# A change to a kernel

A Trainium2 kernel in raw Bass. Each change is traced through the code before it is run; then its result is given, and at the end why.

## The inputs

From the reference program:

~~~python
kernel_name = 'mk_xattn_seq_d1_seqx_r2_d3dc25'
_drawn_inputs = setup_inputs
def setup_inputs(seed: int=0):
    np.random.seed(seed)
    _w = jnp.asarray
    def _rec_inputs():
        import jax
        import jax.numpy as jnp
        _rk = jax.random.key(seed)
        x = -0.0003929 + 0.9999 * jax.random.normal(jax.random.fold_in(_rk, 1), (8, 512, 1024), jnp.float32)
        _lenS = 512 - jax.random.randint(jax.random.fold_in(_rk, 7), (8,), 0, max(1, 512 // 4) + 1, jnp.int32)
        _lenS2 = 512 - jax.random.randint(jax.random.fold_in(_rk, 8), (8,), 0, max(1, 512 // 4) + 1, jnp.int32)
        _ctx_2048P = jax.random.normal(jax.random.fold_in(_rk, 11), (8, 16, 1024), jnp.float32)
        _ctx_2048c = jax.random.dirichlet(jax.random.fold_in(_rk, 511), 0.3 * jnp.ones((16,), jnp.float32), (8, 512))
        _ctx_2048t = jnp.einsum('bsk,bkd->bsd', _ctx_2048c, _ctx_2048P)
        _ctx_2048t = _ctx_2048t * jax.lax.rsqrt(jnp.mean(jnp.square(_ctx_2048t)) + 1e-12) * 0.953939
        ctx_2048 = 2.81802e-05 + 1.00001 * (_ctx_2048t + 0.3 * jax.random.normal(jax.random.fold_in(_rk, 611), (8, 512, 1024), jnp.float32))
        return (x, ctx_2048)
    x, ctx_2048 = _rec_inputs()
    def _L0_xattn_setup():
        import jax, jax.numpy as jnp
        import numpy as np
        B, C1, C2, N = (8, 512, 512, 1024)
        D = C2 // 8
        key = jax.random.key(seed)
        ks = jax.random.split(key, 8)
        s1 = 1.0 / np.sqrt(C1)
        s2 = 1.0 / np.sqrt(C2)
        return {'x1': jax.random.normal(ks[0], (B, C1, N), jnp.float32), 'x2': jax.random.normal(ks[1], (B, C2, N), jnp.float32), 'Wq': jax.random.uniform(ks[2], (D, C1), jnp.float32, -s1, s1), 'bq': jax.random.uniform(ks[3], (D,), jnp.float32, -s1, s1), 'Wk': jax.random.uniform(ks[4], (D, C2), jnp.float32, -s2, s2), 'bk': jax.random.uniform(ks[5], (D,), jnp.float32, -s2, s2), 'Wv': jax.random.uniform(ks[6], (C1, C2), jnp.float32, -s2, s2), 'bv': jax.random.uniform(ks[7], (C1,), jnp.float32, -s2, s2)}
    _L0_xattn_all = _L0_xattn_setup()
    _L0_xattn_in = {k: v for k, v in _L0_xattn_all.items() if k in ('Wq', 'bq', 'Wk', 'bk', 'Wv', 'bv')}
    del _L0_xattn_all
    return {'x': x, 'ctx_2048': ctx_2048, 'L0_xattn_Wq': _L0_xattn_in['Wq'], 'L0_xattn_bq': _L0_xattn_in['bq'], 'L0_xattn_Wk': _L0_xattn_in['Wk'], 'L0_xattn_bk': _L0_xattn_in['bk'], 'L0_xattn_Wv': _L0_xattn_in['Wv'], 'L0_xattn_bv': _L0_xattn_in['bv']}
def setup_inputs(seed=0):
    import zlib
    import numpy as np
    out = dict(_drawn_inputs(seed))
    spreads = {}
    factors = {'L0_xattn_bq': 2.746, 'L0_xattn_bk': 8.0}
    for name, (base, spread) in spreads.items():
        noise = np.random.default_rng([zlib.crc32(name.encode()), seed]).standard_normal(out[name].shape)
        drawn = base * np.exp(spread * noise) if base else spread * noise
        out[name] = jnp.asarray(drawn.astype(out[name].dtype))
    for name, factor in factors.items():
        out[name] = (out[name] * factor).astype(out[name].dtype)
    return out
~~~

## The kernel

This version passes the check below. Parts that the changes do not touch are left out, as marked.

~~~python
from contextlib import ExitStack
import concourse.bass as bass
from concourse import mybir
F32 = mybir.dt.float32
F32R = mybir.dt.float32r
ACT = mybir.ActivationFunctionType
ALU = mybir.AluOpType
AX_X = mybir.AxisListType.X
B, C, N, D = 8, 512, 1024, 64
P = 128
KT = C // P
CT = C // P
MT = N // P
HALVES = 2
NH = N // HALVES
NT = NH // P
ST = HALVES * NT
OG = HALVES * CT
ACC = MT + OG
BANKS = 4
OUTS = 4
WARM = 4
WARM_COLS = 256
Q = 32
NQ = P // Q
PAIRS = MT // 2
DVE_PAIRS = PAIRS // 2 + PAIRS
MOVED = NQ * NQ * 16
V_BANK0 = (0, 1, 2, 3, 0, 1, 0, 1)
Q_BANK = 3
V_BANK = (0, 1, 0, 1, 3, 0, 2, 1)
V_SIDE = (2, 3, 2)
V_ROWS = 3
ROWS_FROM = {2: 3, 3: 0}
FIRST_ROWS = 5
LAST_MS = 2
QH = NH // 2
HEAD = KT * P * N
TAIL = KT * P * NH
WKQ = P * C
def build(nc, x1_d, x2_d, bq_d, bk_d, bv_d, front_d, out_d):
    head_d = front_d[0:HEAD].rearrange("(k p n) -> k p n", k=KT, p=P)
    wkq_d = front_d[HEAD:HEAD + WKQ].rearrange("(p n) -> p n", p=P)
    tail_d = front_d[HEAD + WKQ:HEAD + WKQ + TAIL].rearrange("(j p n) -> j p n", j=KT // 2, p=P)
    with ExitStack() as ctx:
        def sb(name, shape, dt):
            return ctx.enter_context(nc.sbuf_tensor(name, shape, dt))
        def psum(name, shape):
            return ctx.enter_context(nc.psum_tensor(name, shape, F32))
        def sem(name):
            return ctx.enter_context(nc.semaphore(name))
        stage1 = sb("stage1", [P, KT, N], F32)
        stage2 = sb("stage2", [P, KT, N], F32)
        xs_hi = sb("xs_hi", [P, KT, N], F32R)
        xs_lo = sb("xs_lo", [P, KT, N], F32R)
        vt_hi = sb("vt_hi", [P, MT, C], F32R)
        vt_lo = sb("vt_lo", [P, MT, C], F32R)
# ... lines 58 to 68 left out
        full = sums[0:D, :]
        cross = sums[D:2 * D, :]
        o_sb = sb("o_sb", [P, OUTS, NH], F32)
        wv_hi = sb("wv_hi", [P, KT, C], F32R)
        wv_lo = sb("wv_lo", [P, KT, C], F32R)
        wq_s = sb("wq_s", [P, KT, P], F32R)
        wk_s = sb("wk_s", [P, KT, P], F32R)
        ident = sb("ident", [P, P], F32)
        bias_q = sb("bias_q", [D, 1], F32)
        bias_k = sb("bias_k", [D, 1], F32)
        bias_v = sb("bias_v", [P, CT], F32)
        negmax = sb("negmax", [P, ST], F32)
        rowsum = sb("rowsum", [P, ST], F32)
        inv = sb("inv", [P, ST], F32)
        pt_rows = pt_raw[:].rearrange("p i m r -> p m i r")
        raw = pt_raw[:].rearrange("p i m r -> p (i m r)")
        heads = raw.rearrange("p (k n) -> p k n", k=KT)
        head_raw = heads[:, :, 0:NH]
        wv_raw = heads[:, :, NH:N]
        tail_raw = stage2[:, 0:KT // 2, :].rearrange("p j (i n) -> p (j i) n", i=2)
        wk_raw = v_sum[:, 0:KT * D].rearrange("p (k d) -> p k d", d=D)
        wq_raw = v_sum[:, KT * D:2 * KT * D].rearrange("p (k d) -> p k d", d=D)
        probs0 = blocks[:].rearrange("p j m t r -> p (j m t r)").rearrange("p (t n) -> p t n", t=NT)
        probs1 = raw.rearrange("p (t n) -> p t n", t=NT)
        x0_hi = pt_hi[:].rearrange("p (k a) n -> p k (a n)", k=KT)
        x0_lo = pt_lo[:].rearrange("p (k a) n -> p k (a n)", k=KT)
        acc_ps = psum("acc_ps", [P, BANKS, NH])
        s_ps = psum("s_ps", [P, 2, 2, NH])
        s_wkq = sem("s_wkq")
        s_bk = sem("s_bk")
        s_bqv = sem("s_bqv")
        s_in1 = [sem(f"s_in1_{k}") for k in range(KT)]
        s_in2 = [sem(f"s_in2_{k}") for k in range(KT)]
# ... lines 102 to 107 left out
        s_headhi0 = sem("s_headhi0")
# ... lines 109 to 122 left out
        s_wkhi = sem("s_wkhi")
        s_wklo = sem("s_wklo")
        s_wqhi = sem("s_wqhi")
        s_wqlo = sem("s_wqlo")
        s_wvhi = sem("s_wvhi")
# ... lines 128 to 132 left out
        s_x2lo_e = sem("s_x2lo_e")
        s_x2lo_o = sem("s_x2lo_o")
        s_q = sem("s_q")
        s_k = sem("s_k")
        s_qcross = sem("s_qcross")
        s_kcross = sem("s_kcross")
        s_qsum = sem("s_qsum")
        s_ksum = sem("s_ksum")
        s_qhi = sem("s_qhi")
        s_qlo = sem("s_qlo")
# ... lines 143 to 162 left out
        s_acc = sem("s_acc")
        s_qdup_b = sem("s_qdup_b")
        s_side0 = sem("s_side0")
        s_side0_out = sem("s_side0_out")
        s_last = sem("s_last")
        s_end = sem("s_end")
        block = ctx.enter_context(nc.Block())
        def first_probs(t):
            return probs0[:, t, :] if t < NT else probs1[:, t - NT, :]
        def t_banks(t):
            return acc_ps[:, 2:4, :] if t < 2 else s_ps[:, t % 2, :, :]
        def turned(t):
            return t_banks(t).rearrange("p a (m r) -> p (a m) r", r=Q)
        def pt_tile(pt, t):
            return pt.rearrange("p m (i t r) -> p t (m i) r", i=NQ, t=NT)[:, t, :, :]
        def turned_blocks(i):
            return blocks[:, :, :, i, :].rearrange("p j m r -> p m j r")
        def pair(pt, j):
            return pt[:, 2 * j:2 * j + 2, :].rearrange("p m (i r) -> p m i r", r=P)
        def by_rows(x, h):
            return x[:, h * NH:(h + 1) * NH].rearrange("p (i t r) -> p t i r", i=NQ, t=NT)
        def tiles(x, h):
            return x[:, h * NH:(h + 1) * NH].rearrange("p (t i r) -> p t i r", i=NQ, t=NT)
        def out_bank(c, first):
            return (c + 2) % BANKS if first else c
        def out_side(c, first):
            return (out_bank(c, first) + 2) % BANKS
        def half_of(b, h):
            return b * HALVES + h
        @block.sync
        def _(sp):
            def load_x1(b, k):
                sp.dma_start(stage1[:, k, :], x1_d[b, k * P:(k + 1) * P, :]).then_inc(s_in1[k], 16)
            def load_x2(b, k):
                sp.dma_start(stage2[:, k, :], x2_d[b, k * P:(k + 1) * P, :]).then_inc(s_in2[k], 16)
            def residual(b, h, c):
                sp.dma_start(o_sb[:, c, :],
                             x1_d[b, c * P:(c + 1) * P, h * NH:(h + 1) * NH]).then_inc(s_res[c], 16)
            def next_residual(b, h, c):
                sp.wait_ge(s_out[c], half_of(b, h) * 16)
                residual(b, h, c)
            def store(b, h, c):
                sp.wait_ge(s_acc, b * ACC + BANKS + MT + h * CT + c + 1)
                sp.dma_start(out_d[b, c * P:(c + 1) * P, h * NH:(h + 1) * NH],
                             o_sb[:, c, :]).then_inc(s_out[c], 16)
            def store_halves(b, c):
                for i in range(2):
                    sp.wait_ge(s_end, i + 1)
                    sp.dma_start(out_d[b, c * P:(c + 1) * P, NH + i * QH:NH + (i + 1) * QH],
                                 o_sb[:, c, i * QH:(i + 1) * QH]).then_inc(s_out[c], 16)
            def move(b, h):
                sp.wait_ge(s_blk, half_of(b, h) * NT + NT)
                for step in range(NQ):
                    for i in range(NQ):
                        j = (i + step) % NQ
                        sp.dma_start(pt_raw[j * Q:(j + 1) * Q, i, :, :],
                                     blocks[i * Q:(i + 1) * Q, j, :, :, :].rearrange("p m t r -> p m (t r)")
                                     ).then_inc(s_moved, 16)
            def next_x1(b, k):
                sp.wait_ge((s_x1lo_e, s_x1lo_o)[k % 2], b * 2 - 2 + k // 2 + 1)
                load_x1(b, k)
            def next_x2(b, k):
                sp.wait_ge((s_x2lo_e, s_x2lo_o)[k % 2], b * 2 - 2 + k // 2 + 1)
                load_x2(b, k)
            def batch(b, last):
                nb = b + 1
                if not last:
                    for k in range(KT):
                        next_x1(nb, k)
                    for k in (0, 2, 1, 3):
                        next_x2(nb, k)
                move(b, 1)
                store(b, 0, 0)
                store(b, 0, 1)
                next_residual(b, 1, 0)
                for c in (2, 3):
                    store(b, 0, c)
                    next_residual(b, 1, c - 1)
                store(b, 1, 0)
                next_residual(b, 1, 3)
                for c in range(1, CT):
                    if last and c == CT - 1:
                        store_halves(b, c)
                    else:
                        store(b, 1, c)
                    if not last:
                        next_residual(nb, 0, c - 1)
                if not last:
                    move(nb, 0)
                    next_residual(nb, 0, CT - 1)
            def head(k):
                sp.dma_start(heads[:, k, :], head_d[k, :, :]).then_inc(s_head[k], 16)
            def tail(j):
                sp.dma_start(stage2[:, j, :], tail_d[j, :, :]).then_inc(s_tail[j], 16)
            head(0)
            head(1)
            sp.dma_start(v_sum[:], wkq_d).then_inc(s_wkq, 16)
            tail(0)
            head(2)
            head(3)
            tail(1)
            load_x1(0, 0)
            sp.dma_start(bias_k[:], bk_d.rearrange("(d a) -> d a", a=1)).then_inc(s_bk, 16)
            for k in range(1, KT):
                load_x1(0, k)
            sp.dma_start(bias_q[:], bq_d.rearrange("(d a) -> d a", a=1)).then_inc(s_bqv, 16)
            sp.dma_start(bias_v[:], bv_d.rearrange("(p c) -> p c", p=P)).then_inc(s_bqv, 16)
            for c in range(CT):
                residual(0, 0, c)
            sp.wait_ge(s_x2lo_e, 2)
            sp.wait_ge(s_x2lo_o, 2)
            with sp.Fori(0, B - 1) as b:
                batch(b, False)
            batch(B - 1, True)
            for i in range(OUTS):
                sp.wait_ge(s_out[i], 16 * B * HALVES + (16 if i == CT - 1 else 0))
        @block.gpsimd
        def _(pool):
            def low(out, src, hi):
                return nc.gpsimd.tensor_tensor(out, src, hi.bitcast(F32), ALU.subtract)
            nc.gpsimd.memset(ident[:], 0.0).then_inc(s_zero, 1)
            pool.wait_ge(s_zero, 1)
            nc.gpsimd.affine_select(out=ident[:], in_=ident[:], compare_op=ALU.not_equal, fill=1.0, base=0,
                                    pattern=[[-1, P]], channel_multiplier=1).then_inc(s_ident, 1)
            pool.wait_ge(s_wqhi, 1)
            low(wq_s[:, :, D:2 * D], wq_raw, wq_s[:, :, 0:D]).then_inc(s_wqlo, 1)
            def first_k_copies(h):
                cols = slice(h * NH, (h + 1) * NH)
                pool.wait_ge(s_khi, h + 1)
                nc.gpsimd.tensor_copy(k_hh[D:2 * D, cols], k_hh[0:D, cols].bitcast(F32)).then_inc(s_kcopy, 1)
                pool.wait_ge(s_klo, h + 1)
                nc.gpsimd.tensor_copy(k_ll[D:2 * D, cols], k_ll[0:D, cols].bitcast(F32)).then_inc(s_kcopy, 1)
            pool.wait_ge(s_wqlo, 1)
            for h in range(HALVES):
                first_k_copies(h)
            pool.wait_ge(s_kcopy, 4)
            def first_x1_lo_b(k):
                pool.wait_ge(s_x1hi, k + 1)
                low(x0_lo[:, k, NH:N], stage1[:, k, NH:N], x0_hi[:, k, NH:N]).then_inc((s_x1lo_e, s_x1lo_o)[k % 2], 1)
            pool.wait_ge(s_qlo_a, 1)
            first_x1_lo_b(2)
            first_x1_lo_b(3)
            def p_lo(b, j):
                pool.wait_ge(s_phi, half_of(b, 0) * PAIRS + j + 1)
                low(pair(pt_lo, j), pt_rows[:, 2 * j:2 * j + 2, :, :], pair(pt_hi, j)).then_inc(s_plo_odd, 1)
            def x1_lo(b, k):
                pool.wait_ge(s_x1hi, b * KT + k + 1)
                low(xs_lo[:, k, :], stage1[:, k, :], xs_hi[:, k, :]).then_inc((s_x1lo_e, s_x1lo_o)[k % 2], 1)
            def rest(b):
                for i, k in enumerate((0, 2)):
                    pool.wait_ge(s_x2hi, b * KT + i + 1)
                    low(xs_lo[:, k, :], stage2[:, k, :], xs_hi[:, k, :]).then_inc(s_x2lo_e, 1)
                p_lo(b, 1)
                p_lo(b, 3)
            pool.wait_ge(s_norm, NT)
            pool.wait_ge(s_qhi, 1)
            nc.gpsimd.tensor_copy(q_dup[D:2 * D, NH:N], q_st[0:D, NH:N].bitcast(F32)).then_inc(s_qdup_b, 1)
            pool.wait_ge(s_qdup_b, 1)
            pool.wait_ge(s_qlo, 1)
            nc.gpsimd.tensor_copy(q_dup[0:D, NH:N], q_st[D:2 * D, NH:N].bitcast(F32)).then_inc(s_qdup_b, 1)
            pool.wait_ge(s_qdup_b, 2)
            for k in range(KT - 1):
                x1_lo(1, k)
# ... lines 326 to 331 left out
        def _(act):
            def copy(out, in_):
                return nc.scalar.activation(out, in_, ACT.Copy)
            def round_x1(b, k):
                act.wait_ge(s_in1[k], b * 16 + 16)
                copy(xs_hi[:, k, :], stage1[:, k, :]).then_inc(s_x1hi, 1)
            def round_x2(b, k):
                act.wait_ge(s_in2[k], b * 16)
                copy(xs_hi[:, k, :], stage2[:, k, :]).then_inc(s_x2hi, 1)
            def cross_rows(slot):
                return copy(cross[:], s_ps[D:2 * D, slot, :, :].rearrange("p a n -> p (a n)"))
            def q_cross(b):
                act.wait_ge(s_q, b + 1)
                cross_rows(0).then_inc(s_qcross, 1)
            def first_cross(bank, h):
                return copy(cross[:, h * NH:(h + 1) * NH], bank)
            def first_k_cross_a():
                act.wait_ge(s_ka, 1)
                first_cross(s_ps[D:2 * D, 0, 0, :], 0).then_inc(s_kcross_a, 1)
            def first_k_cross_b():
                act.wait_ge(s_k, 1)
                first_cross(s_ps[D:2 * D, 0, 1, :], 1).then_inc(s_kcross, 1)
            def first_k_high(h):
                act.wait_ge((s_ksum_a, s_ksum)[h], 1)
                cols = slice(h * NH, (h + 1) * NH)
                copy(k_hh[0:D, cols], full[:, cols]).then_inc(s_khi, 1)
            def first_q_cross_a():
                act.wait_ge(s_ksum_a, 1)
                act.wait_ge(s_qa, 1)
                first_cross(s_ps[D:2 * D, 1, 0, :], 0).then_inc(s_qcross_a, 1)
            def first_q_cross_b():
                act.wait_ge(s_ksum, 1)
                act.wait_ge(s_q, 1)
                first_cross(acc_ps[D:2 * D, Q_BANK, :], 1).then_inc(s_qcross, 1)
            def first_q_high_a():
                act.wait_ge(s_qsum_a, 1)
                copy(tiles(q_st[0:D, :], 0), by_rows(full, 0)).then_inc(s_qhi_a, 1)
            def first_q_high_b():
                act.wait_ge(s_qsum, 1)
                copy(tiles(q_st[0:D, :], 1), by_rows(full, 1)).then_inc(s_qhi, 1)
            def q_high(b):
                act.wait_ge(s_qsum, b + 1)
                for h in range(HALVES):
                    copy(tiles(q_st[0:D, :], h), by_rows(full, h)).then_inc(s_qhi, 1)
            def q_second(b):
                act.wait_ge(s_qhi, b * 2 + 1)
                copy(q_dup[D:2 * D, :], q_st[0:D, :].bitcast(F32)).then_inc(s_qdup_hi, 1)
                act.wait_ge(s_qlo, b * 2 + 1)
                copy(q_dup[0:D, :], q_st[D:2 * D, :].bitcast(F32)).then_inc(s_qdup_lo, 1)
            def k_cross(b):
                act.wait_ge(s_k, b + 1)
                cross_rows(1).then_inc(s_kcross, 1)
            def k_high(b):
                act.wait_ge(s_ksum, b + 1)
                for h in range(HALVES):
                    cols = slice(h * NH, (h + 1) * NH)
                    copy(k_hh[h * D:(h + 1) * D, cols], full[:, cols]).then_inc(s_khi, 1)
            def v_side(b, m):
                act.wait_ge(s_v, b * MT + m + 1)
                if m > 0:
                    act.wait_ge(s_acc, b * ACC + BANKS + m)
                copy(v_sum[:], acc_ps[:, V_SIDE[m], :]).then_inc(s_vcopy, 1)
            def v_hi_sum(b, m):
                act.wait_ge(s_vsum, b * V_ROWS - V_ROWS + m + 1)
                copy(vt_hi[:, m, :], v_sum[:]).then_inc(s_vhi, 1)
            def first_exp(t):
                act.wait_ge(s_max, t + 1)
# ... lines 399 to 405 left out
            def exp(b, t):
                act.wait_ge(s_max, b * ST + t + 1)
                act.wait_ge(s_blk, b * ST + t - 1)
                nc.scalar.activation(probs[:, t % 2, :], s_ps[:, t % 2, :, :].rearrange("p a n -> p (a n)"),
                                     ACT.Exp, bias=negmax[:, t:t + 1],
                                     accum_out=rowsum[:, t:t + 1]).then_inc(s_exp, 1)
# ... lines 412 to 415 left out
            def first_v_hi(m):
                act.wait_ge(s_v, m + 1)
                copy(vt_hi[:, m, :], acc_ps[:, V_BANK0[m], :]).then_inc(s_vhi, 1)
            def v_hi(b, m):
                act.wait_ge(s_v, b * MT + m + 1)
                copy(vt_hi[:, m, :], acc_ps[:, V_BANK[m], :]).then_inc(s_vhi, 1)
# ... lines 422 to 449 left out
            def batch(b, last, first=False):
                nb = b + 1
                if first:
                    round_x1(nb, 3)
                else:
                    if not last:
                        round_x1(nb, 0)
                        round_x1(nb, 1)
                        round_x1(nb, 2)
                        round_x1(nb, 3)
                if not last:
                    q_cross(nb)
                    round_x2(nb, 0)
                    q_high(nb)
                    round_x2(nb, 2)
                    round_x2(nb, 1)
                    round_x2(nb, 3)
                for j in range(PAIRS):
                    p_hi(b, 1, j)
                if last:
                    return
                q_second(nb)
                k_cross(nb)
                k_high(nb)
                for t in range(NT):
                    exp(nb, t)
                    scale(nb, t)
                v_phase(nb)
            def first_p_hi(t):
                act.wait_ge(s_blk, t + 1)
                copy(pt_tile(pt_hi, t), turned(t)).then_inc(s_phi, 1)
            def head_hi(k):
                act.wait_ge(s_head[k], 16)
                copy(xs_hi[:, k, 0:NH], head_raw[:, k, :]).then_inc(s_headhi, 1)
            def tail_hi(k):
                act.wait_ge(s_tail[k // 2], 16)
                copy(xs_hi[:, k, NH:N], tail_raw[:, k, :]).then_inc(s_x2hi, 1)
            def weight_hi(k):
                act.wait_ge(s_head[k], 16)
                copy(wv_hi[:, k, :], wv_raw[:, k, :]).then_inc(s_wvhi, 1)
            def first_x1_hi(k):
                act.wait_ge(s_in1[k], 16)
                copy(x0_hi[:, k, :], stage1[:, k, :]).then_inc(s_x1hi, 1)
            def first_x1_hi_a(k):
                act.wait_ge(s_in1[k], 16)
                copy(x0_hi[:, k, 0:NH], stage1[:, k, 0:NH]).then_inc(s_xhi_a, 1)
            def first_x1_hi_b(k):
                act.wait_ge(s_in1[k], 16)
                copy(x0_hi[:, k, NH:N], stage1[:, k, NH:N]).then_inc(s_x1hi, 1)
            act.wait_ge(s_head[0], 16)
            copy(wv_hi[:, 0, 0:C // 2], wv_raw[:, 0, 0:C // 2]).then_inc(s_wvhi, 1)
            copy(xs_hi[:, 0, P:NH], head_raw[:, 0, P:NH]).then_inc(s_headhi, 1)
            head_hi(1)
            weight_hi(1)
            act.wait_ge(s_wkq, 16)
            copy(wk_s[:, :, 0:D], wk_raw).then_inc(s_wkhi, 1)
            copy(wq_s[:, :, 0:D], wq_raw).then_inc(s_wqhi, 1)
            tail_hi(0)
            tail_hi(1)
            head_hi(2)
            weight_hi(2)
            head_hi(3)
# ... lines 512 to 561 left out
        def _(dve):
            def sub(out, a, hi):
                return nc.vector.tensor_tensor(out, a, hi.bitcast(F32), ALU.subtract)
            def join(bias, slot):
                return nc.vector.scalar_tensor_tensor(
                    out=full[:], in0=s_ps[0:D, slot, :, :].rearrange("p a n -> p (a n)"), scalar=bias[:, 0:1],
                    in1=cross[:], op0=ALU.add, op1=ALU.add)
# ... lines 569 to 582 left out
            def first_q_sum_a():
                dve.wait_ge(s_bqv, 2 * 16)
                dve.wait_ge(s_klo, 1)
                dve.wait_ge(s_qcross_a, 1)
                first_join(s_ps[0:D, 1, 0, :], bias_q, 0).then_inc(s_qsum_a, 1)
            def first_q_sum_b():
                dve.wait_ge(s_klo, 2)
                dve.wait_ge(s_qcross, 1)
                first_join(acc_ps[0:D, Q_BANK, :], bias_q, 1).then_inc(s_qsum, 1)
            def first_q_low_a():
                dve.wait_ge(s_qhi_a, 1)
                sub(tiles(q_st[D:2 * D, :], 0), by_rows(full, 0), tiles(q_st[0:D, :], 0)).then_inc(s_qlo_a, 1)
            def first_q_low_b():
                dve.wait_ge(s_qhi, 1)
                sub(tiles(q_st[D:2 * D, :], 1), by_rows(full, 1), tiles(q_st[0:D, :], 1)).then_inc(s_qlo, 1)
            def first_k_low(h):
                dve.wait_ge(s_khi, h + 1)
                cols = slice(h * NH, (h + 1) * NH)
                sub(k_ll[0:D, cols], full[:, cols], k_hh[0:D, cols]).then_inc(s_klo, 1)
            def q_low(b):
                for h in range(HALVES):
                    dve.wait_ge(s_qhi, b * 2 + h)
                    sub(tiles(q_st[D:2 * D, :], h), by_rows(full, h), tiles(q_st[0:D, :], h)).then_inc(s_qlo, 1)
            def k_sum(b):
                dve.wait_ge(s_kcross, b + 1)
                join(bias_k, 1).then_inc(s_ksum, 1)
            def k_low(b):
                for h in range(HALVES):
                    dve.wait_ge(s_khi, b * 2 + h + 1)
                    cols = slice(h * NH, (h + 1) * NH)
                    sub(k_ll[h * D:(h + 1) * D, cols], full[:, cols], k_hh[h * D:(h + 1) * D, cols]).then_inc(s_klo, 1)
            def low_x1(b, k):
                dve.wait_ge(s_x1hi, b * KT + k + 1)
                sub(xs_lo[:, k, :], stage1[:, k, :], xs_hi[:, k, :]).then_inc(s_x1lo_o, 1)
            def low_x2(b, k):
                dve.wait_ge(s_x2hi, b * KT + (1 if k == 0 else 4 if k == 3 else 3))
                sub(xs_lo[:, k, :], stage2[:, k, :], xs_hi[:, k, :]).then_inc((s_x2lo_e, s_x2lo_o)[k % 2], 1)
            def neg_max(b, t):
                dve.wait_ge(s_s, b * ST + t + 1)
                nc.vector.tensor_reduce(negmax[:, t:t + 1], s_ps[:, t % 2, :, :].rearrange("p a n -> p (a n)"),
                                        AX_X, ALU.max, negate=True).then_inc(s_max, 1)
            def inverse(t, b=0):
                dve.wait_ge(s_exp, b * ST + t + 1)
                nc.vector.reciprocal(inv[:, t:t + 1], rowsum[:, t:t + 1]).then_inc(s_inv, 1)
            def normalise(b, t):
                dve.wait_ge(s_exp, b * ST + t + 1)
                nc.vector.reciprocal(inv[:, t:t + 1], rowsum[:, t:t + 1]).then_inc(s_inv, 1)
                dve.wait_ge(s_inv, b * ST + t + 1)
                nc.vector.tensor_scalar(probs[:, t % 2, :], probs[:, t % 2, :], inv[:, t:t + 1], None,
# ... lines 632 to 654 left out
            def p_lo(b, h, j):
                dve.wait_ge(s_phi, half_of(b, h) * PAIRS + j + 1)
                sub(pair(pt_lo, j), pt_rows[:, 2 * j:2 * j + 2, :, :], pair(pt_hi, j)).then_inc(s_plo, 1)
            def out(b, h, c, first=False):
                dve.wait_ge(s_o, b * OG + h * CT + c + 1)
                dve.wait_ge(s_res[c], half_of(b, h) * 16 + 16)
                nc.vector.scalar_tensor_tensor(
                    out=o_sb[:, c, :], in0=acc_ps[:, out_bank(c, first), :], scalar=bias_v[:, c:c + 1],
                    in1=o_sb[:, c, :], op0=ALU.add, op1=ALU.add).then_inc(s_acc, 1)
# ... lines 664 to 720 left out
            def batch(b, last, first=False):
                nb = b + 1
                dve.wait_ge(s_plo_odd, b * 2 + 2)
                if first:
                    first_turn(7)
                else:
                    turn(b, 7)
                if not last:
                    if first:
                        dve.wait_ge(s_x1lo_o, 3)
                    else:
                        low_x1(nb, 1)
                    low_x1(nb, 3)
                if first:
                    first_out_main()
                else:
                    out(b, 0, 0)
                out(b, 0, 1, first)
                if not last:
                    dve.wait_ge(s_klo, nb * 2)
                    q_sum(nb)
                    low_x2(nb, 1)
                for j in range(PAIRS):
                    p_lo(b, 1, j)
                if not last:
                    low_x2(nb, 3)
                    q_low(nb)
                out(b, 0, 2, first)
                out(b, 0, 3, first)
                out(b, 1, 0, first)
                if not last:
                    dve.wait_ge(s_qlo, nb * 2 + 1)
                    k_sum(nb)
                    k_low(nb)
                out(b, 1, 1, first)
                if last:
                    out(b, 1, 2)
                    out(b, 1, 3)
                    out_end(b)
                    return
                neg_max(nb, 0)
                inverse(0, nb)
                neg_max(nb, 1)
                turn(nb, 0)
                out_rows(b, 2, first)
                inverse(1, nb)
                neg_max(nb, 2)
                turn(nb, 1)
                inverse(2, nb)
                neg_max(nb, 3)
                turn(nb, 2)
                inverse(3, nb)
                out_rows(b, 3, first)
                turn(nb, 3)
                v_phase(nb)
# ... lines 776 to 782 left out
            def head_lo(k):
                dve.wait_ge(s_headhi, k + 1)
                if k == 0:
                    dve.wait_ge(s_headhi0, 2)
                sub(xs_lo[:, k, 0:NH], head_raw[:, k, :], xs_hi[:, k, 0:NH]).then_inc(s_headlo, 1)
            def tail_lo(k):
                dve.wait_ge(s_x2hi, k + 1)
                sub(xs_lo[:, k, NH:N], tail_raw[:, k, :], xs_hi[:, k, NH:N]).then_inc((s_x2lo_e, s_x2lo_o)[k % 2], 1)
            def weight_lo(k):
                dve.wait_ge(s_wvhi, k + 1)
                sub(wv_lo[:, k, :], wv_raw[:, k, :], wv_hi[:, k, :]).then_inc(s_wvlo, 1)
            def first_x1_lo(k):
                dve.wait_ge(s_x1hi, k + 1)
                sub(x0_lo[:, k, :], stage1[:, k, :], x0_hi[:, k, :]).then_inc(s_x1lo_e, 1)
            def first_x1_lo_a(k):
                if k == 1:
                    dve.wait_ge(s_x1hi, 2)
                else:
                    dve.wait_ge(s_xhi_a, k - 1)
                sub(x0_lo[:, k, 0:NH], stage1[:, k, 0:NH], x0_hi[:, k, 0:NH]).then_inc(s_xlo_a, 1)
            def first_x1_lo_b(k):
                dve.wait_ge(s_x1hi, k + 1)
                sub(x0_lo[:, k, NH:N], stage1[:, k, NH:N], x0_hi[:, k, NH:N]).then_inc((s_x1lo_e, s_x1lo_o)[k % 2], 1)
            nc.vector.memset(negmax[:], 0.0).then_inc(s_acc, BANKS)
            first_hi()
            head_lo(0)
            weight_lo(0)
            head_lo(1)
            weight_lo(1)
            dve.wait_ge(s_wkhi, 1)
            sub(wk_s[:, :, D:2 * D], wk_raw, wk_s[:, :, 0:D]).then_inc(s_wklo, 1)
            tail_lo(0)
            tail_lo(1)
            for k in (2, 3):
                head_lo(k)
                weight_lo(k)
            tail_lo(2)
# ... lines 820 to 870 left out
        def _(pe):
            def project_tile(weights, hi, lo, slot, k):
                for part, x in enumerate((hi, lo)):
                    for h in range(HALVES):
                        mm = nc.tensor.matmul(s_ps[:, slot, h, :], weights[:, k, :], x[:, k, h * NH:(h + 1) * NH],
                                              start=(k == 0 and part == 0), stop=(k == KT - 1 and part == 1))
                return mm
            def scores(t):
                rows = q_st[:, t * P:(t + 1) * P]
                for h in range(HALVES):
                    cols = slice(h * NH, (h + 1) * NH)
                    nc.tensor.matmul(s_ps[:, t % 2, h, :], rows, k_hh[:, cols], start=True, stop=False)
                    mm = nc.tensor.matmul(s_ps[:, t % 2, h, :], rows, k_ll[:, cols], start=False, stop=True)
                mm.then_inc(s_s, 1)
            def scores_rows(t):
                rows = slice(t * P, (t + 1) * P)
                for q_top, q_low, k in ((q_st, q_dup, k_hh), (q_dup, q_st, k_hh), (q_st, q_dup, k_ll)):
                    nc.tensor.matmul(s_ps[:, t % 2, 0, :], q_top[0:D, rows], k[0:D, 0:NH],
                                     start=(q_top is q_st and k is k_hh), stop=(k is k_ll))
                    mm = nc.tensor.matmul(s_ps[:, t % 2, 1, :], q_low[D:2 * D, rows], k[D:2 * D, NH:N],
                                          start=(q_top is q_st and k is k_hh), stop=(k is k_ll))
                mm.then_inc(s_s, 1)
            def scores_first(b, t):
                if t == 0:
                    pe.wait_ge(s_qsum, b + 1)
                    pe.wait_ge(s_qlo, b * 2 + 1)
                    pe.wait_ge(s_qdup_hi, b)
                    pe.wait_ge(s_qdup_lo, b)
                    pe.wait_ge(s_klo, b * 2 + 2)
                else:
                    pe.wait_ge(s_ksum, b + 1)
                scores_rows(t)
            def scores_next_rows(b, t):
                pe.wait_ge(s_exp, b * ST + t - 1)
                scores_rows(t)
            def scores_next(b, t):
                pe.wait_ge(s_exp, b * ST + t - 1)
                scores(t)
            def v_rows(m, k):
                cols = slice(m * P, (m + 1) * P)
                for x, w in ((xs_hi, wv_hi), (xs_hi, wv_lo), (xs_lo, wv_hi)):
                    start = k == 0 and w is wv_hi and x is xs_hi
                    stop = k == KT - 1 and x is xs_lo
                    nc.tensor.matmul(acc_ps[:, V_BANK[m], :], x[0:D, k, cols], w[0:D, k, :], start=start, stop=stop)
                    mm = nc.tensor.matmul(acc_ps[:, V_SIDE[m], :], x[D:2 * D, k, cols], w[D:2 * D, k, :],
                                          start=start, stop=stop)
                return mm
            def v_group(m):
                cols = slice(m * P, (m + 1) * P)
                for k in range(KT):
                    for x, w in ((xs_hi, wv_hi), (xs_hi, wv_lo), (xs_lo, wv_hi)):
                        mm = nc.tensor.matmul(acc_ps[:, V_BANK[m], :], x[:, k, cols], w[:, k, :],
                                              start=(k == 0 and w is wv_hi and x is xs_hi),
                                              stop=(k == KT - 1 and x is xs_lo))
                mm.then_inc(s_v, 1)
            def out_part(b, h, c, m, first=False):
                if m == 0:
                    pe.wait_ge(s_acc, b * ACC + MT + h * CT + c + (2 if (h, c) == (0, 0) else 1))
                if c == 0:
                    if h == 0:
                        pe.wait_ge(s_acc, b * ACC + BANKS + m + 1)
                    if m % 2 == 0:
                        j = m // 2
                        if h == 1:
                            pe.wait_ge(s_plo, b * DVE_PAIRS + PAIRS // 2 + j + 1)
                        elif j % 2 == 0:
                            pe.wait_ge(s_plo, b * DVE_PAIRS + j // 2 + 1)
                        else:
                            pe.wait_ge(s_plo_odd, b * 2 + j // 2 + 1)
                cols = slice(c * P, (c + 1) * P)
                for v, p in ((vt_hi, pt_hi), (vt_hi, pt_lo), (vt_lo, pt_hi)):
                    mm = nc.tensor.matmul(acc_ps[:, out_bank(c, first), :], v[:, m, cols], p[:, m, :],
                                          start=(m == 0 and v is vt_hi and p is pt_hi),
                                          stop=(m == MT - 1 and v is vt_lo))
                if m == MT - 1:
                    mm.then_inc(s_o, 1)
                elif c == CT - 1 and m % 2:
                    mm.then_inc(s_used, 1)
            def first_out_rows(m):
                if m == 0:
                    pe.wait_ge(s_plo, 2)
                    pe.wait_ge(s_plo_odd, 2)
                pe.wait_ge(s_acc, BANKS + m + 1)
                for v, p in ((vt_hi, pt_hi), (vt_hi, pt_lo), (vt_lo, pt_hi)):
                    nc.tensor.matmul(acc_ps[:, out_bank(0, True), :], v[0:D, m, 0:P], p[0:D, m, :],
# ... lines 956 to 978 left out
            def out_last(b, c):
                cols = slice(c * P, (c + 1) * P)
                for m in range(MT - LAST_MS):
                    if m == 0:
                        pe.wait_ge(s_acc, b * ACC + MT + CT + c + 1)
                    for v, p in ((vt_hi, pt_hi), (vt_hi, pt_lo), (vt_lo, pt_hi)):
                        mm = nc.tensor.matmul(acc_ps[:, c, :], v[:, m, cols], p[:, m, :],
# ... lines 986 to 996 left out
            def q_next(b):
                pe.wait_ge(s_exp, b * ST - 1)
                for k in range(KT):
                    pe.wait_ge((s_x1lo_e, s_x1lo_o)[k % 2], b * 2 + k // 2 + 1)
                    mm = project_tile(wq_s, xs_hi, xs_lo, 0, k)
                mm.then_inc(s_q, 1)
            def k_next(b):
                pe.wait_ge(s_exp, b * ST)
                for k in range(KT):
                    pe.wait_ge((s_x2lo_e, s_x2lo_o)[k % 2], b * 2 + k // 2 + 1)
                    mm = project_tile(wk_s, xs_hi, xs_lo, 1, k)
                mm.then_inc(s_k, 1)
            def batch(b, last, first=False):
                nb = b + 1
                for c in range(CT):
                    for m in range(MT):
                        if first and (c, m) == (0, 4):
# ... lines 1014 to 1068 left out
                v_group(6)
                pe.wait_ge(s_acc, nb * ACC + BANKS + 4)
                v_group(7)
            def first_turn(t):
                pe.wait_ge(s_norm, t + 1)
                if t == 0:
                    pe.wait_ge(s_acc, BANKS + 4)
                    pe.wait_ge(s_qsum, 1)
                elif t == 1:
                    pe.wait_ge(s_plo, 1)
                for m in range(MT):
                    mm = nc.tensor.transpose(t_banks(t)[:, m // NT, (m % NT) * P:(m % NT + 1) * P],
                                             probs0[:, t, m * P:(m + 1) * P], ident[:])
                mm.then_inc(s_blk, 1)
            def first_k(k, h):
                for part, x in enumerate((xs_hi, xs_lo)):
                    mm = nc.tensor.matmul(s_ps[:, 0, h, :], wk_s[:, k, :], x[:, k, h * NH:(h + 1) * NH],
                                          start=(k == 0 and part == 0), stop=(k == KT - 1 and part == 1))
                if k == KT - 1:
                    mm.then_inc((s_ka, s_k)[h], 1)
            def first_v_term(k, x, w, rest=None):
                for m in range(BANKS):
                    if m == 1 and rest is not None:
# ... lines 1092 to 1100 left out
            def first_v_group(m, ks=range(KT)):
                if ks[0] == 0:
                    pe.wait_ge(s_acc, BANKS + (1, 2, 5, 6)[m - 4])
                for k in ks:
                    for x, w in ((xs_hi, wv_hi), (xs_hi, wv_lo), (xs_lo, wv_hi)):
# ... lines 1106 to 1202 left out
_INS = ["x", "ctx_2048", "L0_xattn_Wq", "L0_xattn_bq", "L0_xattn_Wk", "L0_xattn_bk", "L0_xattn_Wv", "L0_xattn_bv"]
def kernel(**inputs):
# ... lines 1205 to 1210 left out
    def by_tile(w):
        return w.T.reshape(KT, P, -1)
    first = ctx[0].reshape(KT, P, N)
# ... lines 1214 to 1225 left out
    args = [nc.dram_tensor(name, a.shape, _mybir.dt.from_np(a.dtype), kind="ExternalInput").ap()
            for name, a in arrays.items()]
    out = nc.dram_tensor("out_dram", (B, C, N), F32, kind="ExternalOutput").ap()
# ... lines 1229 to 1232 left out
~~~

## The check

Each version is built for the chip and then run in the instruction-level simulator with its race detector on. The run must end, and the outputs must be finite and agree with the reference within bounds. A version can fail by a data race, a semaphore race, a deadlock, NaN or inf, wrong values, a read of memory that it has not written, or a refusal by the build. The simulator fills memory that was never written with NaN and refuses most reads of bytes that still belong to an earlier tile.

## Change 1, to the kernel above

~~~diff
--- before.py
+++ after.py
@@ -34,6 +34,8 @@
 ROWS_FROM = {2: 3, 3: 0}
 FIRST_ROWS = 5
 LAST_MS = 2
+VW = C - D
+L_MOVES = 2 * NQ * 16
 QH = NH // 2
 HEAD = KT * P * N
 TAIL = KT * P * NH
@@ -72,7 +74,7 @@
         wv_hi = sb("wv_hi", [P, KT, C], F32R)
         wv_lo = sb("wv_lo", [P, KT, C], F32R)
         wq_s = sb("wq_s", [P, KT, P], F32R)
-        wk_s = sb("wk_s", [P, KT, P], F32R)
+        wk_s = sb("wk_s", [P, KT, 3 * D], F32R)
         ident = sb("ident", [P, P], F32)
         bias_q = sb("bias_q", [D, 1], F32)
         bias_k = sb("bias_k", [D, 1], F32)
@@ -80,6 +82,7 @@
         negmax = sb("negmax", [P, ST], F32)
         rowsum = sb("rowsum", [P, ST], F32)
         inv = sb("inv", [P, ST], F32)
+        v_part = sb("v_part", [P, 2, MT, Q], F32)
         pt_rows = pt_raw[:].rearrange("p i m r -> p m i r")
         raw = pt_raw[:].rearrange("p i m r -> p (i m r)")
         heads = raw.rearrange("p (k n) -> p k n", k=KT)
@@ -92,6 +95,9 @@
         probs1 = raw.rearrange("p (t n) -> p t n", t=NT)
         x0_hi = pt_hi[:].rearrange("p (k a) n -> p k (a n)", k=KT)
         x0_lo = pt_lo[:].rearrange("p (k a) n -> p k (a n)", k=KT)
+        part_blocks = cross.rearrange("p (j m r) -> p j m r", j=NQ, m=MT)
+        wk_both = wk_s[:, :, 0:2 * D]
+        wk_v = wk_s[:, :, D:3 * D]
         acc_ps = psum("acc_ps", [P, BANKS, NH])
         s_ps = psum("s_ps", [P, 2, 2, NH])
         s_wkq = sem("s_wkq")
@@ -166,6 +172,13 @@
         s_side0_out = sem("s_side0_out")
         s_last = sem("s_last")
         s_end = sem("s_end")
+        s_wkv = sem("s_wkv")
+        s_klow = sem("s_klow")
+        s_kpre = sem("s_kpre")
+        s_khalf = sem("s_khalf")
+        s_part = sem("s_part")
+        s_part_moved = sem("s_part_moved")
+        s_vlo = sem("s_vlo")
         block = ctx.enter_context(nc.Block())
         def first_probs(t):
             return probs0[:, t, :] if t < NT else probs1[:, t - NT, :]
@@ -218,13 +231,21 @@
                         sp.dma_start(pt_raw[j * Q:(j + 1) * Q, i, :, :],
                                      blocks[i * Q:(i + 1) * Q, j, :, :, :].rearrange("p m t r -> p m (t r)")
                                      ).then_inc(s_moved, 16)
+            def move_part(b, first):
+                sp.wait_ge(s_part, b)
+                if not first:
+                    sp.wait_ge(s_vlo, b * MT - MT)
+                for i in range(2):
+                    for j in range(NQ):
+                        sp.dma_start(v_part[j * Q:(j + 1) * Q, i, :, :],
+                                     part_blocks[i * Q:(i + 1) * Q, j, :, :]).then_inc(s_part_moved, 16)
             def next_x1(b, k):
                 sp.wait_ge((s_x1lo_e, s_x1lo_o)[k % 2], b * 2 - 2 + k // 2 + 1)
                 load_x1(b, k)
             def next_x2(b, k):
                 sp.wait_ge((s_x2lo_e, s_x2lo_o)[k % 2], b * 2 - 2 + k // 2 + 1)
                 load_x2(b, k)
-            def batch(b, last):
+            def batch(b, last, first=False):
                 nb = b + 1
                 if not last:
                     for k in range(KT):
@@ -240,6 +261,8 @@
                     next_residual(b, 1, c - 1)
                 store(b, 1, 0)
                 next_residual(b, 1, 3)
+                if not last:
+                    move_part(nb, first)
                 for c in range(1, CT):
                     if last and c == CT - 1:
                         store_halves(b, c)
@@ -271,7 +294,8 @@
                 residual(0, 0, c)
             sp.wait_ge(s_x2lo_e, 2)
             sp.wait_ge(s_x2lo_o, 2)
-            with sp.Fori(0, B - 1) as b:
+            batch(0, False, first=True)
+            with sp.Fori(1, B - 1) as b:
                 batch(b, False)
             batch(B - 1, True)
             for i in range(OUTS):
@@ -302,18 +326,32 @@
             pool.wait_ge(s_qlo_a, 1)
             first_x1_lo_b(2)
             first_x1_lo_b(3)
+            pool.wait_ge(s_headhi0, 2)
+            pool.wait_ge(s_wvhi, KT)
+            nc.gpsimd.tensor_copy(wk_s[:, :, 2 * D:3 * D], wv_hi[:, :, VW:C].bitcast(F32)).then_inc(s_wkv, 1)
             def p_lo(b, j):
                 pool.wait_ge(s_phi, half_of(b, 0) * PAIRS + j + 1)
                 low(pair(pt_lo, j), pt_rows[:, 2 * j:2 * j + 2, :, :], pair(pt_hi, j)).then_inc(s_plo_odd, 1)
             def x1_lo(b, k):
                 pool.wait_ge(s_x1hi, b * KT + k + 1)
                 low(xs_lo[:, k, :], stage1[:, k, :], xs_hi[:, k, :]).then_inc((s_x1lo_e, s_x1lo_o)[k % 2], 1)
+            def v_low(b, m):
+                if m == 0:
+                    pool.wait_ge(s_part_moved, b * L_MOVES)
+                pool.wait_ge(s_acc, b * ACC + BANKS + m + 1)
+                last = vt_lo[:, m, VW:C].rearrange("p (i r) -> p i r", i=2)
+                nc.gpsimd.tensor_tensor(last, last.bitcast(F32), v_part[:, :, m, :], ALU.add).then_inc(s_vlo, 1)
             def rest(b):
                 for i, k in enumerate((0, 2)):
                     pool.wait_ge(s_x2hi, b * KT + i + 1)
                     low(xs_lo[:, k, :], stage2[:, k, :], xs_hi[:, k, :]).then_inc(s_x2lo_e, 1)
+                for m in range(5):
+                    v_low(b, m)
                 p_lo(b, 1)
+                v_low(b, 5)
                 p_lo(b, 3)
+                v_low(b, 6)
+                v_low(b, 7)
             pool.wait_ge(s_norm, NT)
             pool.wait_ge(s_qhi, 1)
             nc.gpsimd.tensor_copy(q_dup[D:2 * D, NH:N], q_st[0:D, NH:N].bitcast(F32)).then_inc(s_qdup_b, 1)
@@ -340,8 +378,10 @@
                 copy(xs_hi[:, k, :], stage2[:, k, :]).then_inc(s_x2hi, 1)
             def cross_rows(slot):
                 return copy(cross[:], s_ps[D:2 * D, slot, :, :].rearrange("p a n -> p (a n)"))
-            def q_cross(b):
+            def q_cross(b, first):
                 act.wait_ge(s_q, b + 1)
+                if not first:
+                    act.wait_ge(s_part_moved, b * L_MOVES - L_MOVES)
                 cross_rows(0).then_inc(s_qcross, 1)
             def first_cross(bank, h):
                 return copy(cross[:, h * NH:(h + 1) * NH], bank)
@@ -378,9 +418,11 @@
                 copy(q_dup[D:2 * D, :], q_st[0:D, :].bitcast(F32)).then_inc(s_qdup_hi, 1)
                 act.wait_ge(s_qlo, b * 2 + 1)
                 copy(q_dup[0:D, :], q_st[D:2 * D, :].bitcast(F32)).then_inc(s_qdup_lo, 1)
-            def k_cross(b):
-                act.wait_ge(s_k, b + 1)
-                cross_rows(1).then_inc(s_kcross, 1)
+            def k_lower(b):
+                act.wait_ge(s_qlo, b * 2 + 1)
+                act.wait_ge(s_klow, b)
+                nc.scalar.activation(full[:], s_ps[0:D, 0, :, :].rearrange("p a n -> p (a n)"), ACT.Identity,
+                                     bias=bias_k[:, 0:1]).then_inc(s_kpre, 1)
             def k_high(b):
                 act.wait_ge(s_ksum, b + 1)
                 for h in range(HALVES):
@@ -458,7 +500,7 @@
                         round_x1(nb, 2)
                         round_x1(nb, 3)
                 if not last:
-                    q_cross(nb)
+                    q_cross(nb, first)
                     round_x2(nb, 0)
                     q_high(nb)
                     round_x2(nb, 2)
@@ -469,7 +511,7 @@
                 if last:
                     return
                 q_second(nb)
-                k_cross(nb)
+                k_lower(nb)
                 k_high(nb)
                 for t in range(NT):
                     exp(nb, t)
@@ -502,7 +544,7 @@
             head_hi(1)
             weight_hi(1)
             act.wait_ge(s_wkq, 16)
-            copy(wk_s[:, :, 0:D], wk_raw).then_inc(s_wkhi, 1)
+            copy(wk_s[:, :, D:2 * D], wk_raw).then_inc(s_wkhi, 1)
             copy(wq_s[:, :, 0:D], wq_raw).then_inc(s_wqhi, 1)
             tail_hi(0)
             tail_hi(1)
@@ -604,8 +646,17 @@
                     dve.wait_ge(s_qhi, b * 2 + h)
                     sub(tiles(q_st[D:2 * D, :], h), by_rows(full, h), tiles(q_st[0:D, :], h)).then_inc(s_qlo, 1)
             def k_sum(b):
-                dve.wait_ge(s_kcross, b + 1)
-                join(bias_k, 1).then_inc(s_ksum, 1)
+                dve.wait_ge(s_kpre, b)
+                dve.wait_ge(s_k, b + 1)
+                nc.vector.tensor_tensor(full[:], s_ps[0:D, 1, :, :].rearrange("p a n -> p (a n)"), full[:],
+                                        ALU.add).then_inc(s_khalf, 1)
+                dve.wait_ge(s_khalf, b)
+                nc.vector.tensor_tensor(full[:], s_ps[D:2 * D, 1, :, :].rearrange("p a n -> p (a n)"), full[:],
+                                        ALU.add).then_inc(s_ksum, 1)
+            def turn_part(b):
+                nc.vector.transpose(part_blocks.rearrange("p j m r -> p m j r"),
+                                    s_ps[D:2 * D, 0, :, :].rearrange("p a n -> p (a n)")
+                                    .rearrange("p (m j r) -> p m j r", j=NQ, r=Q)).then_inc(s_part, 1)
             def k_low(b):
                 for h in range(HALVES):
                     dve.wait_ge(s_khi, b * 2 + h + 1)
@@ -751,6 +802,7 @@
                 if not last:
                     dve.wait_ge(s_qlo, nb * 2 + 1)
                     k_sum(nb)
+                    turn_part(nb)
                     k_low(nb)
                 out(b, 1, 1, first)
                 if last:
@@ -810,7 +862,7 @@
             head_lo(1)
             weight_lo(1)
             dve.wait_ge(s_wkhi, 1)
-            sub(wk_s[:, :, D:2 * D], wk_raw, wk_s[:, :, 0:D]).then_inc(s_wklo, 1)
+            sub(wk_s[:, :, 0:D], wk_raw, wk_s[:, :, D:2 * D]).then_inc(s_wklo, 1)
             tail_lo(0)
             tail_lo(1)
             for k in (2, 3):
@@ -897,6 +949,7 @@
                     pe.wait_ge(s_qdup_hi, b)
                     pe.wait_ge(s_qdup_lo, b)
                     pe.wait_ge(s_klo, b * 2 + 2)
+                    pe.wait_ge(s_part, b)
                 else:
                     pe.wait_ge(s_ksum, b + 1)
                 scores_rows(t)
@@ -908,27 +961,32 @@
                 scores(t)
             def v_rows(m, k):
                 cols = slice(m * P, (m + 1) * P)
-                for x, w in ((xs_hi, wv_hi), (xs_hi, wv_lo), (xs_lo, wv_hi)):
+                for x, w in ((xs_hi, wv_hi), (xs_lo, wv_hi), (xs_hi, wv_lo)):
                     start = k == 0 and w is wv_hi and x is xs_hi
-                    stop = k == KT - 1 and x is xs_lo
-                    nc.tensor.matmul(acc_ps[:, V_BANK[m], :], x[0:D, k, cols], w[0:D, k, :], start=start, stop=stop)
-                    mm = nc.tensor.matmul(acc_ps[:, V_SIDE[m], :], x[D:2 * D, k, cols], w[D:2 * D, k, :],
+                    stop = k == KT - 1 and w is wv_lo
+                    width = VW if x is xs_lo else C
+                    nc.tensor.matmul(acc_ps[:, V_BANK[m], 0:width], x[0:D, k, cols], w[0:D, k, 0:width],
+                                     start=start, stop=stop)
+                    mm = nc.tensor.matmul(acc_ps[:, V_SIDE[m], 0:width], x[D:2 * D, k, cols], w[D:2 * D, k, 0:width],
                                           start=start, stop=stop)
                 return mm
             def v_group(m):
                 cols = slice(m * P, (m + 1) * P)
                 for k in range(KT):
-                    for x, w in ((xs_hi, wv_hi), (xs_hi, wv_lo), (xs_lo, wv_hi)):
-                        mm = nc.tensor.matmul(acc_ps[:, V_BANK[m], :], x[:, k, cols], w[:, k, :],
+                    for x, w in ((xs_hi, wv_hi), (xs_lo, wv_hi), (xs_hi, wv_lo)):
+                        width = VW if x is xs_lo else C
+                        mm = nc.tensor.matmul(acc_ps[:, V_BANK[m], 0:width], x[:, k, cols], w[:, k, 0:width],
                                               start=(k == 0 and w is wv_hi and x is xs_hi),
-                                              stop=(k == KT - 1 and x is xs_lo))
+                                              stop=(k == KT - 1 and w is wv_lo))
                 mm.then_inc(s_v, 1)
             def out_part(b, h, c, m, first=False):
                 if m == 0:
                     pe.wait_ge(s_acc, b * ACC + MT + h * CT + c + (2 if (h, c) == (0, 0) else 1))
                 if c == 0:
-                    if h == 0:
-                        pe.wait_ge(s_acc, b * ACC + BANKS + m + 1)
+                    if h == 0 and first:
+                        pe.wait_ge(s_acc, BANKS + m + 1)
+                    elif h == 0:
+                        pe.wait_ge(s_vlo, b * MT - MT + m + 1)
                     if m % 2 == 0:
                         j = m // 2
                         if h == 1:
@@ -1000,11 +1058,21 @@
                     pe.wait_ge((s_x1lo_e, s_x1lo_o)[k % 2], b * 2 + k // 2 + 1)
                     mm = project_tile(wq_s, xs_hi, xs_lo, 0, k)
                 mm.then_inc(s_q, 1)
+            def k_pass(weights, x, slot, k):
+                for h in range(HALVES):
+                    mm = nc.tensor.matmul(s_ps[:, slot, h, :], weights[:, k, :], x[:, k, h * NH:(h + 1) * NH],
+                                          start=(k == 0), stop=(k == KT - 1))
+                return mm
             def k_next(b):
+                pe.wait_ge(s_qsum, b + 1)
+                pe.wait_ge(s_wkv, 1)
+                for k in range(KT):
+                    pe.wait_ge((s_x2lo_e, s_x2lo_o)[k % 2], b * 2 + k // 2 + 1)
+                    mm = k_pass(wk_v, xs_lo, 0, k)
+                mm.then_inc(s_klow, 1)
                 pe.wait_ge(s_exp, b * ST)
                 for k in range(KT):
-                    pe.wait_ge((s_x2lo_e, s_x2lo_o)[k % 2], b * 2 + k // 2 + 1)
-                    mm = project_tile(wk_s, xs_hi, xs_lo, 1, k)
+                    mm = k_pass(wk_both, xs_hi, 1, k)
                 mm.then_inc(s_k, 1)
             def batch(b, last, first=False):
                 nb = b + 1
@@ -1082,7 +1150,7 @@
                 mm.then_inc(s_blk, 1)
             def first_k(k, h):
                 for part, x in enumerate((xs_hi, xs_lo)):
-                    mm = nc.tensor.matmul(s_ps[:, 0, h, :], wk_s[:, k, :], x[:, k, h * NH:(h + 1) * NH],
+                    mm = nc.tensor.matmul(s_ps[:, 0, h, :], wk_both[:, k, :], x[:, k, h * NH:(h + 1) * NH],
                                           start=(k == 0 and part == 0), stop=(k == KT - 1 and part == 1))
                 if k == KT - 1:
                     mm.then_inc((s_ka, s_k)[h], 1)
~~~

### Trace

1. Hunks in order.
- Constants `VW` = 448, `L_MOVES` = 128.
- `wk_s` grows to [128, 4, 192]; new `v_part` [128, 2, 8, 32] fp32; views `part_blocks` (on `cross`), `wk_both` (columns 0:128), `wk_v` (64:192).
- Seven new semaphores.
- SP: `move_part`, 8 DMAs `part_blocks` to `v_part`; batch 0 peeled from the loop.
- Pool: copy of `wv_hi[:, :, 448:512]` into `wk_s[:, :, 128:192]`; `v_low` adds `v_part` into `vt_lo[:, m, 448:512]`.
- ACT: `q_cross` gains a wait; `k_cross` becomes `k_lower` (slot 0 to `full`); Wk hi moves to columns 64:128.
- DVE: `k_sum` is two adds from slot 1; new `turn_part`; Wk lo moves to 0:64.
- PE: `s_part` wait in `scores_first`; narrower `xs_lo` term in `v_rows`, `v_group`; `out_part` waits on `s_vlo`; two-pass `k_next`; `first_k` uses `wk_both`.

2. Arithmetic. Slot 0 = `wk_v`ᵀ·`xs_lo`: partitions 0:64 hold Wk_hi·x_lo, 64:128 hold Wv_hi[448:512]·x_lo. Slot 1 holds lo·hi on 0:64 and hi·hi on 64:128. `full` = slot 0 rows + bias + both halves of slot 1; only lo·lo is dropped. `first_k` swaps the halves, and their sum is unchanged. Weights stay 128 columns wide, with a row step of 192.

3. `turn_part` values. Output [r, m, j, c] in quadrant i receives the element of channel 448+32i+c at column m·128+j·32+r. `move_part` puts it on partition j·32+r of `v_part[:, i, m, c]`, which matches `vt_lo[p, m, 448+32i+c]`. The layout is right. The eight destinations are disjoint, and waits use whole multiples of 128.

4. Pool weight copy. Waits are `s_headhi0` ≥ 2 and `s_wvhi` ≥ 4. `s_wvhi` counts the first-half copy of tile 0, then `weight_hi(1)`, `(2)`, presumably `(3)`, which gives 4. Columns 256:512 of tile 0 come from `first_hi`, which is left out, so that writer is not judged.

5. Slot 0, `k_next(1)`. Are the q readers finished before the PE overwrites? `pe.wait_ge(s_qsum, 2)` follows `q_sum(1)`; its body is left out, but it joins `cross`, written by `q_cross`. `k_lower(1)` waits `s_qlo` ≥ 3 (one first increment plus two from `q_low(1)`) and `s_klow` ≥ 1, so `full` is free and slot 0 is complete. `k_lower(7)`: 15 and 7, both reachable.

6. Bank collisions on slot 0. `k_lower` (ACT) reads partitions 0:64, `turn_part` (DVE) reads 64:128 of the same banks. The Trainium skill, PSUM page, states that different quadrants of one bank run clean. Besides, `k_sum` waits `s_kpre` ≥ b ahead of `turn_part` on DVE's queue, which also carries `s_klow` to it. `scores_first(b, 0)` rewrites slot 0 after `s_part` ≥ b and `s_klo`; closed. Slot 1 is rewritten at t = 1 after `s_ksum` ≥ b+1, posted by the second add.

7. `cross` as a transpose target. The earlier reader is `q_sum(b)` on DVE; the chain `s_qsum` → PE → `s_klow` → `s_kpre` → DVE orders it. The next writer `q_cross(2)` waits `s_part_moved` ≥ 128, the DMAs of `move_part(1)`. The next `turn_part(2)` follows `q_cross(2)` through `q_sum(2)`. `move_part(2)` waits `s_vlo` ≥ 8, all reads of `v_part` by `v_low(1, ·)`. Counts agree up to `move_part(7)`: `s_part` 7, `s_vlo` 48.

8. Semaphore `s_part_moved`. Can increments of `move_part(2)` meet the wait for 128? They issue after `s_part` ≥ 2, which follows `q_cross(2)`'s wait, and after `s_vlo` ≥ 8, which follows Pool's wait. Both waits have passed by then.

9. Operand legality. `k_sum`'s second add has in0 in PSUM at partition 64 and `full` in SBUF at 0: one PSUM input, one SBUF input. The start-partition check in the Trainium skill, VectorE page, concerns SBUF inputs only. `v_low` reads two SBUF operands from partition 0 on Pool. `turn_part` is a DVE transpose out of PSUM on [64, 8, 4, 32] with a permuted output; whether the builder takes it, the Trainium skill does not say. Space grows by 1 KiB + 2 KiB per partition; the total cannot be formed with lines 58 to 68 left out.

10. PSUM bits. Each V group starts at full width 512 with `start`, so the 448-wide term accumulates on set bits; `stop` lands on the last full-width matmul. Batch 0's `first_v_group` keeps all three full terms.

11. Pool order in `rest(1)`. x2 lows for k = 0, 2 post `s_x2lo_e`, then `v_low(1, 0)` waits `s_part_moved` ≥ 128 and `s_acc` ≥ 16+4+1 = 21. Pool's x1 lows: for batch 1 they precede `rest(1)`; lines 326 to 331 are left out, so later placement is unseen. Does `move_part(1)` need anything behind `v_low`? SP reaches it after `store(0, 1, 0)` (`s_acc` ≥ 4+8+4+1 = 17, `out(0,1,0)`, which DVE issues before `k_sum(1)`). `turn_part(1)` needs `k_lower(1)` on ACT, after `p_hi(0,1,·)` and `q_second(1)`, and `s_k` ≥ 2 from PE. None needs Pool beyond the x2 lows.

12. `k_next` now waits `s_qsum` first. `q_sum(1)` on DVE comes after `out(0,0,1)`, needing `s_o` ≥ 2. If PE placed `k_next` before finishing group (0,1), a cycle would form. The PE `batch` is left out; `q_low(nb)` and `low_x2(nb, 3)` follow `q_sum` on DVE, and `k_next` already waited on `s_x2lo_o` from `low_x2(nb, 1)`, issued after `q_sum(nb)`. No new cycle arises.

13. Pool's `p_lo(b, 1)` now sits behind `v_low(b, 0..4)`, needing `s_acc` ≥ b·16+9, and `p_lo(b, 3)` behind m = 5 (b·16+10). DVE waits `s_plo_odd` ≥ 2b+2 at the top of `batch(b)`, after its `v_phase(b)` ended the previous trip. PE's `out_part(b,0,0,2)` needs `s_plo_odd` ≥ 2b+1 and `s_vlo` ≥ 8b−5. If PE ran these parts before `v_group(4)`, deadlock would follow. The printed tail ends with `v_group(6)`, `v_group(7)`, and `out_part` starts the next `batch`, so all V groups precede it as far as printed. DVE's `v_phase` uses `s_plo` for pairs 0 and 2, posted by DVE itself. Whether it waits on Pool inside is unseen.

14. Removed wait in `out_part`: `s_acc` ≥ b·16+4+m+1 is replaced by `s_vlo` ≥ 8b−8+m+1; `v_low(b, m)` itself waits on that `s_acc` value, so `vt_hi` and `vt_lo` stay covered. `v_low` touches a different m each time, and the same m only a batch later, through PE and DVE. Batch 0 passes `first`; `first_out_rows` keeps its `s_acc` waits.

15. Neighbours on DVE. `k_sum`'s adds are separated by `s_khalf`. `k_low` waits `s_khi`. On ACT, `k_lower` writes `full` after `q_high` read it: `s_qlo` follows `s_qhi`. `bias_k` was waited for by DVE in batch 0, and that order reaches ACT through `s_qlo`. `s_kcross` keeps only its first increment, with no printed later waiter.

16. Weighing. No printed line shows an unordered access, a miscount or a cycle. The riskiest new access is `turn_part` writing `cross` and the DMAs reading it, closed by `act.wait_ge(s_part_moved, b * L_MOVES - L_MOVES)` and `sp.wait_ge(s_part, b)`. The open risks are a build refusal (space, the PSUM-source transpose) and unseen ordering in `v_phase`. The forecast is a pass.

Verdict before the run: it passes the check (chance of passing: 62 in 100).

### Result

The version failed with a data race.

~~~text
RaceCondition: Serialization hazard (Pool instruction with Q7 core 4 writing SBUF partitions 64-79 then Pool instruction with Q7 core 0 writing SBUF partitions 64-79): the earlier instruction is Pool instruction #15 and engine Pool is only synchronized with Pool instructions through #14 when the current instruction issues; two Q7 cores both reading, or both writing, the same 16 SBUF partitions at the same time can corrupt data and hang the Pool engine (seen on trn2 hardware). Make the Pool engine wait for the earlier instruction's completion before it issues the current one.
Earlier instruction:
I-427 :  PL TensorCopy wait:S[s_wvhi]>=4 out=[dt.float32r@wk_s_set+128:[[768, 128], [192, 4], [1, 64]]] in=[dt.float32@wv_hi_set+448:[[2048, 128], [512, 4], [1, 64]]]  update:S[s_wkv]++1
Current instruction:
I-430 :  PL TensorCopy wait:S[s_qhi]>=1 out=[dt.float32r@q_dup_set+66048:[[1024, 64], [1, 512]]] in=[dt.float32@q_st_set+512:[[1024, 64], [1, 512]]]  update:S[s_qdup_b]++1
~~~

## Trying a fix

The message names two Pool instructions writing partitions 64-79 on different Q7 cores. I-427, instruction #15, is change 1's new copy into `wk_s`: its output starts at partition 0, so core 4 owns 64-79. I-430 copies into `q_dup[D:2 * D, NH:N]`, whose output starts at 64, so core 0 owns them. Between the two stand only waits for `s_norm` and `s_qhi`; they cover Pool through #14. The new copy posts `s_wkv`, but its only printed waiter is PE's `k_next`, so program order alone separates the copies. Pool must wait for `s_wkv` at 1 before I-430. Directly after I-427 would also do; beside the other waits guards the conflicting use. The second `q_dup` copy already waits for `s_qdup_b`, and `v_low` starts at partition 0 like its printed neighbours `low`.

~~~diff
--- before.py
+++ after.py
@@ -354,4 +354,5 @@
                 v_low(b, 7)
             pool.wait_ge(s_norm, NT)
+            pool.wait_ge(s_wkv, 1)
             pool.wait_ge(s_qhi, 1)
             nc.gpsimd.tensor_copy(q_dup[D:2 * D, NH:N], q_st[0:D, NH:N].bitcast(F32)).then_inc(s_qdup_b, 1)
~~~

The wait makes I-427 complete before I-430 issues, so cores 4 and 0 cannot write partitions 64-79 together. `s_wkv` is raised once, by an earlier instruction on Pool, so the count is reachable, no later increment races with it, and no cycle or space is added. The risk is a second fault in the later batches, which this failure hid: the `cross` transfers, `v_low` beside the left-out lines, or the new PE order. A pass is more likely than not. Chance of passing: 69 in 100.

The patched version passed the check.

The run confirms that the fault is gone and that nothing behind it failed the check; the patched version was not run on a chip. The patch cures the fault: Pool now really waits for the copy into `wk_s` before it issues the copy into `q_dup`. It gives up any overlap of those two copies across the Q7 cores. No other printed place needs the same wait.

## Why change 1 failed

Two Q7 cores must not both read, or both write, the same 16 partitions at once, even in different tensors, and cores are counted from the operand's start partition. The Trainium skill, GPSIMD Engine Reference, says consecutive Pool instructions are no barrier between cores. Before the change, `first_x1_lo_b(3)` came last before the `q_dup` copies and was likely covered through `s_qhi`, which the printed ACT and DVE lines tie to `s_q`; the PE lines that raise `s_q` in batch 0 are left out.

The trace in hindsight. Step 4, "Pool weight copy", checked only the waits in front of the copy and never asked who waits on `s_wkv` or what Pool issues next. Step 15, "Neighbours on DVE", covered DVE and ACT and skipped Pool. No step asked whether Pool's program order was enough.

The functions defined after the copy emit nothing there, so the `q_dup[D:2 * D, NH:N]` copy comes next in Pool's stream. Pool's other printed copies that start at different partitions are fenced by waits on its own semaphores: `pool.wait_ge(s_wqlo, 1)` before `first_k_copies`, `pool.wait_ge(s_kcopy, 4)` after, and an `s_qdup_b` wait after each `q_dup` copy.

Step 16, "No printed line shows an unordered access", is therefore false. The counts in steps 7, 11, 13 and 14 recount correctly. The open risks it named, space, the PSUM-source transpose and the ordering in `v_phase`, are the same code in the patched version and did not fail there.

To carry over. When an instruction is added to Pool's stream, find the Pool instructions before and after it that may still run beside it. If two of them both read, or both write, the same 16 partitions through operands that start at different partitions, so that different cores serve those partitions, check that Pool waits, directly or through another engine, on the earlier one's completion, even when the tensors differ.
